# A change to a kernel

A Trainium2 kernel in raw Bass. Each change is traced through the code before it is run; then its result is given, and at the end why.

## The inputs

The reference program's inputs, by name, type and shape:

~~~text
x: float32 [3125, 64]
src: int32 [103125]
dst: int32 [103125]
edge_attr_16: float32 [103125, 16]
edge_attr_64: float32 [103125, 64]
edge_attr_9: float32 [103125, 9]
L0_gnn_W_in: float32 [64, 128]
L0_gnn_b_in: float32 [128]
L0_gnn_eW1: float32 [4, 256, 64]
L0_gnn_eb1: float32 [4, 64]
L0_gnn_eW2: float32 [4, 64, 64]
L0_gnn_eb2: float32 [4, 64]
L0_gnn_nW1: float32 [4, 192, 128]
L0_gnn_nb1: float32 [4, 128]
L0_gnn_nW2: float32 [4, 128, 128]
L0_gnn_nb2: float32 [4, 128]
L0_gnn_W_out: float32 [128, 64]
L0_gnn_b_out: float32 [64]
L1_gnn_Wq: float32 [64, 128]
L1_gnn_Cqk: float32 [64, 9, 128]
L1_gnn_Cv: float32 [64, 9, 128]
L1_gnn_k_w1: float32 [64, 64]
L1_gnn_k_b1: float32 [64]
L1_gnn_k_w2: float32 [64, 128]
L1_gnn_k_b2: float32 [128]
L1_gnn_v_w1: float32 [64, 64]
L1_gnn_v_b1: float32 [64]
L1_gnn_v_w2: float32 [64, 128]
L1_gnn_v_b2: float32 [128]
L1_gnn_W_out: float32 [128, 64]
L1_gnn_W_self: float32 [64, 64]
L1_gnn_gamma: float32 [64]
L1_gnn_beta: float32 [64]
L2_gnn_W1: float32 [144, 64]
L2_gnn_b1: float32 [64]
L2_gnn_W2: float32 [64, 64]
L2_gnn_b2: float32 [64]
L2_gnn_W3: float32 [128, 64]
L2_gnn_b3: float32 [64]
~~~

## The kernel

This version passes the check below. Parts that the changes do not touch are left out, as marked.

~~~python
from contextlib import ExitStack
import concourse.bass as bass
from concourse import mybir
ALU = mybir.AluOpType
ACT = mybir.ActivationFunctionType
AX = mybir.AxisListType
F32 = mybir.dt.float32
BF16 = mybir.dt.bfloat16
I32 = mybir.dt.int32
P = 128
N = 3125
NE = 103125
NB = -(-N // P)
NPAD = NB * P
W = 8
# ... lines 16 to 23 left out
GT = 4
GE = GT * P
PER = {"s": 1, "d": 1}
TILES = {o: groups(PER[o]) * PER[o] for o in "sd"}
G = TILES["d"] // GT
D = 64
# ... lines 30 to 32 left out
CH = 5
CHN = CH * P
HALF = CHN // 2
# ... lines 36 to 38 left out
A, S = 16, 9
H, HD = 8, 16
# ... lines 41 to 51 left out
KQ = 16
# ... lines 53 to 56 left out
PT = (NE + NB * NB * (P - 1)) // P
PT = -(-PT // W) * W
# ... lines 59 to 64 left out
class Signal:
    def __init__(self, nc, ctx, name):
        self.sem = ctx.enter_context(nc.semaphore("s_" + name))
        self.n = 0
    def at(self, ins, by=1):
        self.n += by
        ins.then_inc(self.sem, by)
# ... lines 72 to 74 left out
    def live(self, s):
        return not self.fixed or 0 <= self.t - s < self.n
    def has(self, s, lag):
        return not self.fixed or self.t - s - lag >= 0
    def i(self, s):
        return self.t - s if self.fixed else self.t * self.u + (self.j - s)
    def buf(self, s, n=2):
        return (self.j - s) % n
    def uses(self, s, n=2):
        return (self.t - s) // n + 1 if self.fixed else self.t * (self.u // n) + (self.j - s) // n + 1
def turns(eng, n, depth, lead, body, unroll=2):
    total = n + depth
    lead = -(-lead // unroll) * unroll
    loops = (n - 1 - lead) // unroll
    if loops < 2:
        lead, loops = total, 0
    for t in range(lead):
        body(Turn(n, unroll, t, t % unroll, True))
    if loops:
        with eng.Fori(lead // unroll, lead // unroll + loops) as r:
            for j in range(unroll):
                body(Turn(n, unroll, r, j, False))
        for t in range(lead + loops * unroll, total):
            body(Turn(n, unroll, t, t % unroll, True))
def build(nc, x_in, src_in, dst_in, ea16, ea64, ea9, L0_W_in, L0_b_in, L0_eW1, L0_eb1, L0_eW2, L0_eb2, L0_nW1,
# ... lines 100 to 102 left out
    with ExitStack() as ctx:
        signals = {}
        def sig(name):
            if name not in signals:
                signals[name] = Signal(nc, ctx, name)
            return signals[name]
        def sb(name, shape, dt=F32):
            return ctx.enter_context(nc.sbuf_tensor(name, shape, dt))
        def dram(name, shape, dt=F32):
            return nc.dram_tensor(name, shape, dt, kind="Internal").ap()
        PS = ctx.enter_context(nc.psum_tensor("psum", [P, 8 * 512], F32))
        bank = [PS[:, b * 512:(b + 1) * 512] for b in range(8)]
# ... lines 115 to 121 left out
        def step(ins):
            done.at(ins)
            dve.wait_ge(done.sem, done.n)
# ... lines 125 to 134 left out
        before = sb("before", [P, P])
# ... lines 136 to 163 left out
        def split_bias(row3, parts3, work):
            hi, mid, low, left = work
# ... lines 166 to 183 left out
        sq = sb("sq", [P, NB, D])
# ... lines 185 to 206 left out
        def tmp(name, shape, dt=F32):
            return pre.enter_context(nc.sbuf_tensor(name, shape, dt))
# ... lines 209 to 254 left out
        def ts(name, shape, dt=F32):
            return sorting.enter_context(nc.sbuf_tensor(name, shape, dt))
# ... lines 257 to 265 left out
        iota_ps, earlier = bank[2][:, 0:P], bank[2][:, P:2 * P]
# ... lines 267 to 424 left out
        def digits_of(k, s_):
# ... lines 426 to 428 left out
            dve.tensor_tensor(oh_lo[j][:], iota_ps.unsqueeze(1).broadcast_to([P, W, P]),
                              lo8[:, bass.ds(i * W, W)].unsqueeze(2).broadcast_to([P, W, P]), ALU.is_equal).then_inc(digits.sem, 1)
# ... lines 431 to 467 left out
            def turn(k):
                if k.live(0):
                    if k.has(0, 2):
                        dve.wait_ge(counted.sem, counted.n + k.i(0) - 1)
                    digits_of(k, 0)
# ... lines 473 to 477 left out
            def turn(k):
                if k.live(0):
                    i, j = k.i(0), k.buf(0)
                    pe.wait_ge(digits.sem, digits.n + i + 1)
                    pe.nop(nofuse=True)
                    for t in range(W):
                        ins = pe.matmul(bank[3][:, 0:NB], oh_lo[j][:, t, :], oh_hi[j][:, t, :], start=False, stop=True, skip_group_check=True)
                    ins.then_inc(counted.sem, 1)
# ... lines 486 to 494 left out
        def places_sp():
            def turn(k):
                if k.live(0):
                    i, j = k.i(0), k.buf(0)
                    if k.has(0, 2):
                        sp.wait_ge(turned_lo.sem, turned_lo.n + i - 1)
                        sp.nop(nofuse=True)
                    sp.dma_start(lo_bc[j][:], lorow[bass.ds(i * (W * P), W * P)].partition_broadcast(P)).then_inc(lo_in[j].sem, 16)
                    if k.has(0, 2):
                        sp.wait_ge(tie_set.sem, tie_set.n + i - 1)
                        sp.nop(nofuse=True)
                    sp.dma_start(node_bc[j][:], noderow[bass.ds(i * (W * P), W * P)].partition_broadcast(P)).then_inc(node_in[j].sem, 16)
# ... lines 507 to 509 left out
            def turn(k):
                if k.live(2):
                    i, j = k.i(2), k.buf(2)
                    pe.wait_ge(snapped.sem, snapped.n + i + 1)
                    pe.wait_ge(turned_lo.sem, turned_lo.n + i + 1)
                    if k.has(2, 1):
                        pe.wait_ge(picked.sem, picked.n + i * 3 - 2)
                    pe.nop(nofuse=True)
                    for t in range(W):
                        ins = pe.matmul(bank[5][:, t * NB:(t + 1) * NB], oh_loT[:, t * P:(t + 1) * P], snap[j][:, t * NB:(t + 1) * NB], start=True, stop=True)
                    ins.then_inc(gathered.sem, 1)
                if k.live(1):
                    i, j = k.i(1), k.buf(1)
                    pe.wait_ge(digits.sem, digits.n + i + 1)
                    if k.has(1, 1):
                        pe.wait_ge(snapped.sem, snapped.n + i)
                    pe.nop(nofuse=True)
                    pe.matmul(bank[4][:, 0:(W + 1) * NB], ident[:], snap[1 - j][:, W * NB:(W + 1) * NB].unsqueeze(1).broadcast_to([P, W + 1, NB]),
                              start=True, stop=True, skip_group_check=True)
                    for t in range(W):
                        ins = pe.matmul(bank[4][:, (t + 1) * NB:(W + 1) * NB], oh_lo[j][:, t, :],
                                        oh_hi[j][:, t, :].unsqueeze(1).broadcast_to([P, W - t, NB]), start=False, stop=True, skip_group_check=True)
                    ins.then_inc(prefixed.sem, 1)
            turns(pe, NT8, 2, 5, turn)
        def places_act():
            def turn(k):
                if k.live(1):
                    i, j = k.i(1), k.buf(1)
                    act.wait_ge(prefixed.sem, prefixed.n + i + 1)
                    if k.has(1, 2):
                        act.wait_ge(gathered.sem, gathered.n + i - 1)
                    act.copy(snap[j][:], bank[4][:, 0:(W + 1) * NB]).then_inc(snapped.sem, 1)
            turns(act, NT8, 2, 5, turn)
        def places_dve():
            def turn(k):
                if k.live(2):
# ... lines 546 to 554 left out
                    dve.tensor_tensor(pos8[:, bass.ds(i * W, W)], nrank[:], ties[j][:], ALU.add).then_inc(picked.sem, 1)
# ... lines 556 to 559 left out
                if k.live(1):
# ... lines 561 to 564 left out
                    dve.tensor_scalar(oh_loT[:], lo_bc[j][:], lane[:, 0:1], None, ALU.is_equal).then_inc(turned_lo.sem, 1)
                    if k.has(1, 1):
                        dve.wait_ge(tie_set.sem, tie_set.n + i)
                    dve.tensor_copy(nodec[:], node8[:, bass.ds(i * W, W)]).then_inc(column_set.sem, 1)
# ... lines 569 to 617 left out
        def transpose_nodes(src_t, dst_t):
# ... lines 619 to 627 left out
            def nodes_act():
                for i in range(NCH):
                    act.wait_ge(turned.sem, turned.n + i + 1)
                    act.copy(dst_t[:, i * CHN:(i + 1) * CHN], PS[0:D, i % 2 * 1024:i % 2 * 1024 + CHN]).then_inc(evicted.sem, 1)
# ... lines 632 to 683 left out
        def node_products(of, wide):
# ... lines 685 to 689 left out
            def products_dve():
                for i in range(NCH):
                    dve.wait_ge(product.sem, product.n + i + 1)
                    dve.tensor_tensor(
                        ptab[:, i * CH * D:(i + 1) * CH * D].rearrange("p (b f) -> p b f", f=D), out_of(i)[:, :, 0, :],
                        b1[:].unsqueeze(1).broadcast_to([P, CH, D]), ALU.add).then_inc(p_kept.sem, 1)
# ... lines 696 to 706 left out
            def products_act():
                for i in range(NCH):
# ... lines 709 to 711 left out
                    act.copy(rows_of[i % 2], out_of(i)[:, :, 1, :]).then_inc(evicted.sem, 1)
# ... lines 713 to 929 left out
        def pairs_pe(t):
# ... lines 931 to 969 left out
            if 0 <= u < NG16:
# ... lines 971 to 976 left out
                to = bank[4 + u % 2][:, 0:2 * W * NB]
# ... lines 978 to 988 left out
        whole, left = TILES["s"] // P, TILES["s"] % P
# ... lines 990 to 1058 left out
        def factor_act():
# ... lines 1060 to 1062 left out
            def turn(k):
# ... lines 1064 to 1076 left out
                if k.live(5):
# ... lines 1078 to 1082 left out
                    act.copy(eo[j][:, :, 0:OKV], PS[:, lo * 512:lo * 512 + EW * OKV].rearrange("p (t f) -> p t f", f=OKV)).then_inc(e_out.sem, 1)
# ... lines 1084 to 1089 left out
                if k.live(3):
# ... lines 1091 to 1094 left out
                    act.copy(einT[j][:], bank[0][0:D, 0:EW * P]).then_inc(e_turnT.sem, 1)
# ... lines 1096 to 1131 left out
        def net_buffers(of):
            stack = ctx.enter_context(ExitStack())
            def nb(name, shape, dt=F32):
                return stack.enter_context(nc.sbuf_tensor(f"{name}_{of}", shape, dt))
# ... lines 1136 to 1143 left out
        def edge_messages(o, local, feature=None, opening={}):
# ... lines 1145 to 1153 left out
            def messages_sp():
                def turn(k):
                    if k.live(0):
                        i, j = k.i(0), k.buf(0)
                        if k.has(0, 2):
                            sp.wait_ge(oht_set.sem, oht_set.n + i - 1)
                            sp.nop(nofuse=True)
                        sp.dma_start(kr[j][:], keyrow[o][bass.ds(i * (W * P), W * P)].partition_broadcast(P)).then_inc(keys_in[j].sem, 16)
                        if k.fixed and k.t == 2 and "sp" in opening:
                            opening["sp"]()
                        if feature:
                            if k.has(0, 2):
                                sp.wait_ge(fe_turned.sem, fe_turned.n + i - 1)
                                sp.nop(nofuse=True)
                            sp.dma_start(fe[j][:], slot_rows[:, bass.ds(i * (W * FD), W * FD)]).then_inc(feat_in[j].sem, 16)
                turns(sp, n, depth, lead, turn, AHEAD)
            def messages_pool():
                def turn(k):
                    if k.live(0):
                        i, j = k.i(0), k.buf(0, AHEAD)
                        pool.wait_ge(gi_set.sem, gi_set.n + i + 1)
                        if k.has(0, AHEAD):
                            pool.wait_ge(pre_done.sem, pre_done.n + i - (AHEAD - 1))
                        pool.nop(nofuse=True)
                        for c_ in range(W):
                            pool.indirect_dma_start(gx[j][:, c_, :], None, xr, bass.IndirectOffsetOnAxis(ap=gi[j][:, c_:c_ + 1], axis=0)).then_inc(rows_in[j].sem, 16)
                turns(pool, n, depth, lead, turn, AHEAD)
            def messages_pe():
                def turn(k):
# ... lines 1183 to 1209 left out
                    if k.live(4):
# ... lines 1211 to 1216 left out
                        for q in range(GT):
                            ins = pe.matmul(bank[2][:, q * P:(q + 1) * P], h1[:, q * P:(q + 1) * P], w2[:], start=False, stop=True,
                                            skip_group_check=True)
# ... lines 1220 to 1232 left out
            def messages_act():
                def turn(k):
                    if k.fixed and k.t == 5 and "act" in opening:
                        opening["act"]()
                    if k.live(4):
                        i, j = k.i(4), k.buf(4)
                        act.wait_ge(pre_turned.sem, pre_turned.n + i + 1)
                        if k.has(4, 1):
                            act.wait_ge(second.sem, second.n + i)
                        act.activation(h1[:], bank[1][:, :], ACT.Silu).then_inc(silu1.sem, 1)
                    if feature and k.live(3):
                        i, j = k.i(3), k.buf(3)
                        act.wait_ge(fe_turned.sem, fe_turned.n + i + 1)
                        if k.has(3, 1):
                            act.wait_ge(local_done.sem, local_done.n + i)
                        act.copy(feT[:], bank[4][0:4 * FD, 0:2 * P]).then_inc(fe_kept.sem, 1)
                    if k.live(4):
                        i, j = k.i(4), k.buf(4)
                        act.wait_ge(second.sem, second.n + i + 1)
                        if k.has(4, 2):
                            act.wait_ge(summed.sem, summed.n + i - 1)
                        act.activation(msg[j][:], bank[2][:, :], ACT.Silu).then_inc(silu2.sem, 1)
                turns(act, n, depth, lead, turn, AHEAD)
            def messages_dve():
                def turn(k):
                    if k.fixed and k.t == 7 and "dve" in opening:
                        opening["dve"]()
                    if k.live(0):
# ... lines 1261 to 1263 left out
                        dve.tensor_copy(gi[j][:], gidx[o][:, bass.ds(i * W, W)]).then_inc(gi_set.sem, 1)
                    if k.live(3):
# ... lines 1266 to 1269 left out
                        dve.tensor_scalar(oht[:], kr[j][:], lane[:, 0:1], None, ALU.is_equal).then_inc(oht_set.sem, 1)
                    if k.live(5):
# ... lines 1272 to 1274 left out
                        dve.tensor_tensor(
                            ohs[j][:], node_iota[:].unsqueeze(1).broadcast_to([P, W, P]),
                            key[o][:, bass.ds(i * W, W)].unsqueeze(2).broadcast_to([P, W, P]), ALU.is_equal).then_inc(oh_set.sem, 1)
# ... lines 1278 to 1330 left out
        def gather_p(i):
            bl = blocks_of(pe, "s", i)
            for t in range(W):
                ins = pe.matmul(bank[0][:, t * D:(t + 1) * D], oht[:, t * P:(t + 1) * P],
                                ptab[:, bass.ds(bl[t // PER["s"]] * D, D)], start=True, stop=True)
# ... lines 1336 to 1361 left out
        def node_stage(l, last):
# ... lines 1363 to 1365 left out
            next_ps = PS[:, 6 * 512:6 * 512 + CHN].rearrange("p (b k f) -> p b k f", b=CH, k=2)
            def stage_pe():
# ... lines 1368 to 1371 left out
                def first_of_two(i):
                    if i >= 2:
                        pe.wait_ge(z_silu.sem, z_silu.n + i - 1)
                    for k in range(2):
                        s_ = slice(i * CHN + k * HALF, i * CHN + (k + 1) * HALF)
                        to = bank[2 * (i % 2) + k][:, 0:HALF]
                        pe.matmul(to, m1a[:], hT[:, s_], start=True, stop=False)
                        ins = pe.matmul(to, m1b[:], aggT[:, s_], start=False, stop=True)
# ... lines 1380 to 1388 left out
                def products(i):
# ... lines 1390 to 1396 left out
                    for b in range(CH):
# ... lines 1398 to 1400 left out
                        else:
                            ins = pe.matmul(PS[:, 6 * 512 + b * P:6 * 512 + (b + 1) * P], h_, w1[:].rearrange("p k f -> p (k f)"), start=True, stop=True)
# ... lines 1403 to 1412 left out
            def stage_act():
                act.wait_ge(m_in.sem, m_in.n)
                def silu(i):
# ... lines 1416 to 1418 left out
                    of = PS[:, 2 * (i % 2) * 512:(2 * (i % 2) + 2) * 512].rearrange("p (k n) -> p k n", k=2)[:, :, 0:HALF]
                    act.activation(z1s[i % 2][:].rearrange("p (k n) -> p k n", k=2), of, ACT.Silu, bias=c1[:, 0:1]).then_inc(z_silu.sem, 1)
                def evict(i):
# ... lines 1422 to 1424 left out
                    act.copy(qsts[i % 2][:], next_ps[:, :, 1, :]).then_inc(evicted.sem, 1)
# ... lines 1426 to 1434 left out
            def stage_dve():
# ... lines 1436 to 1439 left out
                def h(i):
                    dve.wait_ge(z2_done.sem, z2_done.n + i + 1)
                    s_ = hT[:, i * CHN:(i + 1) * CHN].rearrange("p (k n) -> p k n", k=2)
                    dve.scalar_tensor_tensor(s_, halves(4), c2[:, 0:1], s_, ALU.add, ALU.add).then_inc(h_set.sem, 1)
                def keep(i):
                    dve.wait_ge(formed.sem, formed.n + i + 1)
                    dve.tensor_tensor(ptab[:, i * CH * D:(i + 1) * CH * D].rearrange("p (b f) -> p b f", f=D), next_ps[:, :, 0, :],
                                      b1[:].unsqueeze(1).broadcast_to([P, CH, D]), ALU.add).then_inc(p_kept.sem, 1)
                def add(i):
                    dve.wait_ge(formed.sem, formed.n + i + 1)
                    s_ = xn[:, i * CH:(i + 1) * CH, :]
                    dve.tensor_tensor(s_, s_, out_ps, ALU.add).then_inc(summed_up.sem, 1)
                    dve.wait_ge(summed_up.sem, summed_up.n + i + 1)
                    step(dve.tensor_tensor(s_, s_, b_out[:].unsqueeze(1).broadcast_to([P, CH, D]), ALU.add))
# ... lines 1454 to 1508 left out
        def chunk_banks(l):
            m = 0
            for h in range(2):
                ng = chunk_part(l, h)[1] // GT
# ... lines 1513 to 1515 left out
        def chunk_pe(l):
            pe.wait_ge(chunk_in.sem, chunk_in.n)
            kept = chunk_kept.n
            for m, h, g0, ng in chunk_banks(l):
# ... lines 1520 to 1522 left out
                for g in range(ng):
                    ins = pe.transpose(bank[4 + m % 4][0:GT * FD, g * P:(g + 1) * P],
                                       chunk[h][:, (g0 + g) * GT:(g0 + g + 1) * GT, :].rearrange("p t r -> p (t r)"), ident[:])
                chunk_turned.at(ins)
        def chunk_act(l):
            turned = chunk_turned.n - len(list(chunk_banks(l)))
            act.wait_ge(features_out.sem, features_out.n)
            for m, h, g0, ng in chunk_banks(l):
                act.wait_ge(chunk_turned.sem, turned + m + 1)
                chunk_kept.at(act.copy(turnedc[h][:, g0 * P:(g0 + ng) * P], bank[4 + m % 4][0:GT * FD, 0:ng * P]))
        def features_out_sp(l):
            sp.wait_ge(chunk_kept.sem, chunk_kept.n)
            sp.nop(nofuse=True)
            for h in range(2):
                t0, w = chunk_part(l, h)
                to = shT[:, t0 * P:(t0 + w) * P].rearrange("s (g t e) -> s t g e", t=GT, e=P)
                rows_out.at(sp.dma_start(slot_rows[:, t0 * FD:(t0 + w) * FD], chunk[h][:, 0:w, :].rearrange("p t r -> p (t r)")), 16)
                to_n = nodeT[1 + t0 * P:1 + (t0 + w) * P].rearrange("(a g t e) -> a t g e", a=1, t=GT, e=P)
                for t in range(GT):
                    features_out.at(sp.dma_start(to_n[:, t, :, :], turnedc[h][t * FD + F_NODE:t * FD + F_NODE + 1, 0:w // GT * P].rearrange("s (g e) -> s g e", e=P)), 16)
                    features_out.at(sp.dma_start(to[:, t, :, :], turnedc[h][t * FD + F_SH:t * FD + F_SH + S, 0:w // GT * P].rearrange("s (g e) -> s g e", e=P)), 16)
# ... lines 1544 to 1555 left out
        def t1(name, shape, dt=F32):
            return ctx1.enter_context(nc.sbuf_tensor(name, shape, dt))
# ... lines 1558 to 1604 left out
        def pair_scatter_pool(c):
# ... lines 1606 to 1609 left out
            pair_gone[j].at(pool.indirect_dma_start(
                pair_slots, bass.IndirectOffsetOnAxis(ap=pair_row[:, c:c + 1], axis=0), key["s"][:, c:c + 1], None,
                bounds_check=PT * P - 1, oob_is_err=False), 16)
# ... lines 1613 to 1625 left out
        sp.nop(nofuse=True)
# ... lines 1627 to 1634 left out
        def q_pe():
            for m in range(NY):
# ... lines 1637 to 1644 left out
                if m % 2 and i < NCH:
# ... lines 1646 to 1648 left out
                    for b in range(CH):
                        at = i % 2 * 1024 + b * P
                        ins = pe.matmul(PS[:, at:at + P], xT[:, i * CHN + b * P:i * CHN + (b + 1) * P], wq[:], start=True, stop=True)
                    ins.then_inc(product.sem, 1)
        def q_act():
            for i in range(NCH):
                act.wait_ge(product.sem, product.n + i + 1)
                at = i % 2 * 1024
                act.copy(qtab[:, i * CHN:(i + 1) * CHN], PS[:, at:at + CHN]).then_inc(evicted.sem, 1)
# ... lines 1658 to 1686 left out
        def t2(name, shape, dt=F32):
            return loop1.enter_context(nc.sbuf_tensor(name, shape, dt))
        gi1 = [t2(f"gi1{j}", [P, GT], I32) for j in range(2)]
        gx2 = [t2(f"gx2{j}", [P, GT, XW]) for j in range(AHEAD)]
        sh_last = [t2(f"sh_last{j}", [P, GT]) for j in range(2)]
        wkv = [t2(f"wkv{j}", [P, GT, WD]) for j in range(2)]
        shb = [t2(f"shb{j}", [P, KC, GE]) for j in range(2)]
        xT2 = [oh[:, j * GT:(j + 1) * GT, :].rearrange("p t e -> p (t e)") for j in range(2)]
        xa = [t2(f"xa{j}", [P, KC, GE]) for j in range(2)]
        oht1 = [oht[:, j * GE:(j + 1) * GE] for j in range(2)]
        kv = [t2(f"kv{j}", [P, GT, OKV]) for j in range(2)]
        qk = t2("qk", [P, GT, H * HD])
        att = [t2(f"att{j}", [P, GT * H]) for j in range(2)]
        join()
        names1 = (["gi1_set", "turned1", "xT_set", "xa_set", "sh_set", "gx_read", "q_here", "oht1_set", "qk_set", "att_set", "att_kept"]
                  + [f"{x}{p}" for x in ("main", "sum", "kv") for p in range(GT // 2)])
# ... lines 1703 to 1712 left out
        def logits_sp():
            def turn(k):
                if k.live(0):
                    i, j = k.i(0), k.buf(0)
                    upto(sp, "oht1_set", k, 0, 2)
                    sp.nop(nofuse=True)
                    sp.dma_start(kr[j][:, 0:GE], keyrow["d"][bass.ds(i * GE, GE)].partition_broadcast(P)).then_inc(keys_in1[j].sem, 16)
                    upto(sp, "xa_set", k, 0, 2)
                    sp.nop(nofuse=True)
                    for s_ in range(S - 1):
                        sp.dma_start(shb[j][s_ % 2 * D:(s_ % 2 + 1) * D, s_ // 2, :],
                                     shT[s_:s_ + 1, bass.ds(i * GE, GE)].rearrange("a n -> (a n)").partition_broadcast(D)).then_inc(feat_in1[j].sem, 16)
            turns(sp, G, depth1, lead1, turn, AHEAD)
        def logits_pool():
            def turn(k):
                if k.live(0):
                    i, j, r = k.i(0), k.buf(0), k.buf(0, AHEAD)
                    upto(pool, "gi1_set", k, 0)
                    upto(pool, "turned1", k, 0, AHEAD)
                    upto(pool, "gx_read", k, 0, AHEAD)
                    pool.nop(nofuse=True)
                    for t in range(GT):
                        pool.indirect_dma_start(gx2[r][:, t, :], None, xr2, bass.IndirectOffsetOnAxis(ap=gi1[j][:, t:t + 1], axis=0)).then_inc(rows_in1[r].sem, 16)
                    for c in range(SIDE * i, SIDE * (i + 1)):
                        pair_scatter_pool(c)
            pool.wait_ge(pair_set.sem, pair_set.n)
            turns(pool, G, depth1, G + depth1, turn, AHEAD)
            for c in range(SIDE * G, TW):
                pair_scatter_pool(c)
        def logits_pe():
# ... lines 1743 to 1753 left out
            def turn(k):
                main_x(k, 0)
                main_x(k, 1)
                if k.live(3):
                    i, j = k.i(3), k.buf(3)
                    upto(pe, "oht1_set", k, 3)
                    upto(pe, "qk_set", k, 3, 1)
                    pe.nop(nofuse=True)
                    bl = blocks_of(pe, "d", i, GT)
                    for t in range(GT):
                        ins = pe.matmul(bank[4][:, t * P:(t + 1) * P], oht1[j][:, t * P:(t + 1) * P], qtab[:, bass.ds(bl[t] * P, P)], start=True, stop=True)
                    ins.then_inc(s1["q_here"].sem, 1)
                if k.live(1):
                    i, j, r = k.i(1), k.buf(1), k.buf(1, AHEAD)
                    pe.wait_ge(rows_in1[r].sem, rows_in1[r].n + k.uses(1, AHEAD) * (16 * GT))
                    upto(pe, "xT_set", k, 1, 1)
                    pe.nop(nofuse=True)
                    for t in range(GT):
                        ins = pe.transpose(bank[0][0:D, t * P:(t + 1) * P], gx2[r][:, t, 0:D], ident[:])
                    ins.then_inc(s1["turned1"].sem, 1)
                main_x(k, 2)
                main_x(k, 3)
            turns(pe, G, depth1, lead1, turn, AHEAD)
        def logits_act():
            def turn(k):
                if k.live(4):
# ... lines 1780 to 1783 left out
                    act.dma_start(vtab[:, bass.ds(i * (GT * H * HD), GT * H * HD)].rearrange("p (t f) -> p t f", f=H * HD),
                                  kv[j][:, :, H * HD:OKV]).then_inc(v_out[j].sem, 16)
                if k.live(2):
# ... lines 1787 to 1790 left out
                    act.dma_start(wkv[j][:], wide_rows[:, bass.ds(i * GT, GT), :]).then_inc(wrows_in[j].sem, 16)
                if k.live(4):
# ... lines 1793 to 1795 left out
                    act.copy(attall[:, bass.ds(i * (GT * H), GT * H)], att[j][:]).then_inc(s1["att_kept"].sem, 1)
                if k.live(1):
# ... lines 1798 to 1800 left out
                    act.copy(xT2[j][0:D, :], bank[0][0:D, :])
                    act.copy(xT2[j][D:P, :], bank[0][0:D, :]).then_inc(s1["xT_set"].sem, 1)
            turns(act, G, depth1, lead1, turn, AHEAD)
        def logits_dve():
# ... lines 1805 to 1830 left out
            def turn(k):
                if k.live(0):
                    i, j = k.i(0), k.buf(0)
                    if k.has(0, 2):
                        r = k.buf(2, AHEAD)
                        dve.wait_ge(rows_in1[r].sem, rows_in1[r].n + k.uses(2, AHEAD) * (16 * GT))
                    dve.tensor_copy(gi1[j][:], gidx["d"][:, bass.ds(i * GT, GT)]).then_inc(s1["gi1_set"].sem, 1)
                factors(k, 1, 4)
                if k.live(4):
# ... lines 1840 to 1844 left out
                    dve.tensor_tensor(qk[:], kv[j][:, :, 0:H * HD], bank[4][:, :].rearrange("p (t f) -> p t f", t=GT), ALU.mult).then_inc(s1["qk_set"].sem, 1)
# ... lines 1846 to 1848 left out
                if k.live(3):
# ... lines 1850 to 1852 left out
                    dve.tensor_scalar(oht1[j], kr[j][:, 0:GE], lane[:, 0:1], None, ALU.is_equal).then_inc(s1["oht1_set"].sem, 1)
                if k.live(3):
                    i, j = k.i(3), k.buf(3)
                    dve.tensor_copy(sh_last[j][:], last_sh[:, bass.ds(i * GT, GT)]).then_inc(s1["sh_set"].sem, 1)
# ... lines 1857 to 1862 left out
            turns(dve, G, depth1, lead1, turn, AHEAD)
# ... lines 1864 to 1871 left out
        for j in range(AHEAD):
            rows_in1[j].n += 16 * GT * (G // AHEAD)
# ... lines 1874 to 1883 left out
        def t4(name, shape, dt=F32):
            return loop3.enter_context(nc.sbuf_tensor(name, shape, dt))
# ... lines 1886 to 1913 left out
        def rows1_act():
            for q in range(MQ // 4):
                act.wait_ge(rows_turned1.sem, rows_turned1.n + q + 1)
                act.copy(lrow[:, q * 4 * P:(q + 1) * 4 * P], bank[q % 4][:, :]).then_inc(rows_kept1.sem, 1)
# ... lines 1918 to 1930 left out
        def across(order):
            pe.wait_ge(done.sem, done.n)
            pe.nop(nofuse=True)
            for x in range(3):
                ins = pe.matmul(PS[0:1, 4 * 512 + x * P:4 * 512 + (x + 1) * P], ends[:, x:x + 1], ident[:], start=True, stop=True)
# ... lines 1936 to 1938 left out
            step(dve.tensor_copy(oht[0:1, 0:3 * P], PS[0:1, 4 * 512:4 * 512 + 3 * P]))
            for k in range(1, KQ):
                to, of = (k, k - 1) if order > 0 else (KQ - 1 - k, KQ - k)
                linked = to if order > 0 else of
                step(dve.tensor_tensor(ctmp[:], crow[:, :, of], erow[:, 2, :, of], ALU.add))
                step(dve.tensor_tensor(ctmp[:], ctmp[:], erow[:, 0, :, of], ALU.max))
                step(dve.tensor_tensor(crow[:, :, to], ctmp[:], erow[:, 1, :, linked], ALU.add))
# ... lines 1946 to 1960 left out
        def back1_dve():
            for q in range(MQ // 4):
                dve.wait_ge(back_turned.sem, back_turned.n + q + 1)
                for m in range(4):
                    a = by_tile[:, q * 4 + m, :, :]
                    ins = dve.tensor_tensor(a, a, bank[q % 4][:, m * P:(m + 1) * P].rearrange("p (h k) -> p h k", k=KQ), ALU.subtract)
                ins.then_inc(less_set.sem, 1)
        def exp_act():
            act.wait_ge(less_set.sem, less_set.n + MQ // 4)
            for c in range(4):
                part_ = attall[:, c * TILES["d"] * H // 4:(c + 1) * TILES["d"] * H // 4]
                act.activation(part_, part_, ACT.Exp).then_inc(ex_set.sem, 1)
# ... lines 1973 to 2001 left out
        def t3(name, shape, dt=F32):
            return loop2.enter_context(nc.sbuf_tensor(name, shape, dt))
# ... lines 2004 to 2015 left out
        def psum_of(j, t):
            b = 1 + 3 * j + t // 3
            return PS[:, b * 512 + t % 3 * AW:b * 512 + (t % 3 + 1) * AW]
        def sums_sp():
            def turn(k):
                if k.live(0):
                    i, r = k.i(0), k.buf(0, AHEAD)
                    upto(sp, "msg_set", k, 0, AHEAD)
                    sp.nop(nofuse=True)
                    sp.dma_start(v_in[r][:].rearrange("p t f -> p (t f)"), vtab[:, bass.ds(i * (W * H * HD), W * H * HD)]).then_inc(v_here[r].sem, 16)
            turns(sp, G2, depth2, lead2, turn, AHEAD)
        def sums_pe():
            def turn(k):
                if k.live(2):
                    i, j = k.i(2), k.buf(2)
                    upto(pe, "oh1_set", k, 2)
                    upto(pe, "msg_set", k, 2)
                    upto(pe, "exs", k, 2)
                    if k.has(2, 2):
                        pe.wait_ge(acc_set.sem, acc_set.n + (i - 1) * W)
                    pe.nop(nofuse=True)
                    for t in range(W):
                        ins = pe.matmul(psum_of(j, t), ohs2[j][:, t, :], msg1[j][:, t, :], start=True, stop=True)
                    ins.then_inc(s1["summed1"].sem, 1)
            turns(pe, G2, depth2, lead2, turn, AHEAD)
        def sums_act():
            def turn(k):
                if k.live(1):
                    i, j = k.i(1), k.buf(1)
                    upto(act, "summed1", k, 1, 2)
                    act.nop(nofuse=True)
                    act.copy(msg1[j][:, :, 0:H * (HD + 1)].rearrange("p t (h d) -> p t h d", h=H)[:, :, :, HD],
                             attall[:, bass.ds(i * (W * H), W * H)].rearrange("p (t h) -> p t h", h=H)).then_inc(s1["exs"].sem, 1)
            turns(act, G2, depth2, lead2, turn, AHEAD)
        def sums_dve():
            def turn(k):
                if k.live(1):
                    i, j, r = k.i(1), k.buf(1), k.buf(1, AHEAD)
                    upto(dve, "summed1", k, 1, 2)
                    dve.tensor_tensor(
                        ohs2[j][:], node_iota[:].unsqueeze(1).broadcast_to([P, W, P]),
                        key["d"][:, bass.ds(i * W, W)].unsqueeze(2).broadcast_to([P, W, P]), ALU.is_equal).then_inc(s1["oh1_set"].sem, 1)
                    dve.wait_ge(v_here[r].sem, v_here[r].n + k.uses(1, AHEAD) * 16)
                    dve.tensor_tensor(
                        msg1[j][:, :, 0:H * (HD + 1)].rearrange("p t (h d) -> p t h d", h=H)[:, :, :, 0:HD],
                        v_in[r][:].rearrange("p t (h d) -> p t h d", h=H),
                        attall[:, bass.ds(i * (W * H), W * H)].rearrange("p (t h) -> p t h", h=H).unsqueeze(3).broadcast_to([P, W, H, HD]),
                        ALU.mult).then_inc(s1["msg_set"].sem, 1)
                if k.live(3):
                    i, j = k.i(3), k.buf(3)
                    upto(dve, "summed1", k, 3)
                    dve.nop(nofuse=True)
                    for t, b in enumerate(blocks_of(dve, "d", i)):
                        a = (acc, acc_odd)[t % 2][:, bass.ds(b * AW, AW)]
                        if t >= 2 or k.has(3, 1):
                            dve.wait_ge(acc_set.sem, acc_set.n + i * W + t - 1)
                            dve.nop(nofuse=True)
                        dve.tensor_tensor(a, a, psum_of(j, t), ALU.add).then_inc(acc_set.sem, 1)
            turns(dve, G2, depth2, lead2, turn, AHEAD)
# ... lines 2075 to 2090 left out
        def update1_dve():
            step(dve.tensor_tensor(acc[:], acc[:], acc_odd[:], ALU.add))
            dve.tensor_copy(deg[:], av[:, :, AW - 1])
            for i in range(NCH):
# ... lines 2095 to 2099 left out
                for b in range(CH):
                    ins = dve.tensor_tensor(
                        upd[:, b * P:(b + 1) * P].rearrange("p (h d) -> p h d", h=H), a4[:, b, :, 0:HD],
                        den[:, b * H:(b + 1) * H].unsqueeze(2).broadcast_to([P, H, HD]), ALU.mult)
# ... lines 2104 to 2109 left out
        def update1_pe():
            for i in range(NCH):
# ... lines 2112 to 2115 left out
                for b in range(CH):
                    ins = pe.transpose(PS[:, b * P:(b + 1) * P], upd[:, b * P:(b + 1) * P], ident[:])
# ... lines 2118 to 2126 left out
        def update1_act():
            for i in range(NCH):
# ... lines 2129 to 2131 left out
                act.copy(updT[:], PS[:, 0:CHN]).then_inc(evicted.sem, 1)
# ... lines 2133 to 2148 left out
        step(dve.tensor_tensor(att_o[:], att_o[:], mu[:].unsqueeze(1).broadcast_to(across), ALU.subtract))
        step(dve.tensor_scalar(att_o[:, NB - 1, :], att_o[:, NB - 1, :], real[:, 0:1], None, ALU.mult))
        step(dve.tensor_tensor(sq[:], att_o[:], att_o[:], ALU.mult))
        step(dve.tensor_reduce(part[:], sq[:].rearrange(by_f), AX.X, ALU.add))
# ... lines 2153 to 2161 left out
        step(dve.tensor_tensor(att_o[:], att_o[:], part[:].unsqueeze(1).broadcast_to(across), ALU.mult))
        step(dve.tensor_tensor(att_o[:], att_o[:], beta[:].unsqueeze(1).broadcast_to(across), ALU.add))
        step(dve.tensor_tensor(xn[:], xn[:], att_o[:], ALU.add))
        layernorm(xn)
        ctx1.close()
        net, gi, gx, msg, h1, pre_s, aggT, ohs = net_buffers("l2")
        fe = [sb(f"fe{j}", [P, W * FD]) for j in range(2)]
        feT = sb("feT", [4 * FD, 2 * P])
        qst_c = sb("qst_c", [P, CH, D])
        dinv = sb("dinv", [P, NB])
        some = sb("some", [P, NB])
        pair_val = sb("pair_val", [P, PT])
        pair_int = sb("pair_int", [P, PT], I32)
        pair_from, pair_to = sb("pair_from", [P, PT]), sb("pair_to", [P, PT])
# ... lines 2176 to 2182 stand in the diff
        zero_b = sb("zero_b", [1, 512], BF16)
        step(dve.memset(aggT[:], 0.0))
        transpose_nodes(xn, xT)
        node_products(xT, w1n)
        def degrees():
            dve.memset(zero_b[:], 0.0)
            dve.tensor_scalar(some[:], deg[:], 0.0, None, ALU.is_gt)
            var_done.at(dve.tensor_scalar(dinv[:], deg[:], 1.0, None, ALU.max))
            act.wait_ge(var_done.sem, var_done.n)
            sd_done.at(act.activation(dinv[:], dinv[:], ACT.Sqrt))
# ... lines 2193 to 2195 left out
        def gather_p_features(i):
            bl = blocks_of(pe, "d", i)
            for c_ in range(2):
                for half in range(2):
                    at = (2 * c_ + half) * P
                    pe.matmul(bank[0][:, at:at + P], feT[:, c_ * P:(c_ + 1) * P], w1e[half],
                              start=at == 0, stop=True, skip_group_check=True)
            for t in range(W):
                ins = pe.matmul(bank[0][:, t * D:(t + 1) * D], oht[:, t * P:(t + 1) * P],
                                ptab[:, bass.ds(bl[t // PER["d"]] * D, D)], start=False, stop=True, skip_group_check=True)
# ... lines 2206 to 2213 left out
        def pairs_split_dve():
            dve.wait_ge(pair_in.sem, pair_in.n)
            for val, whole_, high, low in ((pair_val, pair_int, pair_from, pair_to), (blk_val, blk_int, blk_from, blk_to)):
                bits = 7 if val is pair_val else 10
                step(dve.tensor_copy(whole_[:], val[:]))
                if bits == 7:
                    step(dve.tensor_scalar(pair_val[:].bitcast(I32), whole_[:], bits, None, ALU.logical_shift_right))
                    step(dve.tensor_copy(high[:], pair_val[:].bitcast(I32)))
                    step(dve.tensor_scalar(whole_[:], whole_[:], P - 1, None, ALU.bitwise_and))
                    step(dve.tensor_copy(low[:], whole_[:]))
# ... lines 2224 to 2231 stand in the diff
        def update2_dve():
            def bias(i):
                dve.wait_ge(product.sem, product.n + i + 1)
                dve.tensor_tensor(qs[i % 2][:], bank[i % 2][:, 0:CH * D].rearrange("p (b f) -> p b f", f=D),
                                  b3[:].unsqueeze(1).broadcast_to([P, CH, D]), ALU.add).then_inc(biased.sem, 1)
            def add(i):
                dve.wait_ge(silu_done.sem, silu_done.n + i + 1)
                s_ = xn[:, i * CH:(i + 1) * CH, :]
                step(dve.tensor_tensor(s_, s_, qs[i % 2][:], ALU.add))
            bias(0)
# ... lines 2242 to 2251 left out
                    pe.matmul(o, xT[:, mine], w3a, start=True, stop=False)
                    ins = pe.matmul(o, aggT[:, mine], w3b, start=False, stop=True)
                ins.then_inc(product.sem, 1)
        def update2_act():
            for i in range(NCH):
                act.wait_ge(biased.sem, biased.n + i + 1)
                act.activation(qs[i % 2][:], qs[i % 2][:], ACT.Silu).then_inc(silu_done.sem, 1)
        update2_dve()
        update2_pe()
        update2_act()
# ... lines 2262 to 2347 stand in the diff
        result.at(sp.dma_start(out[0:(NB - 1) * P, :].rearrange("(b p) f -> p b f", p=P), xn[:, 0:NB - 1, :]), 16)
        result.at(sp.dma_start(out[(NB - 1) * P:N, :], xn[0:N - (NB - 1) * P, NB - 1, :]), 16)
        sp.wait_ge(result.sem, result.n)
        sp.nop(nofuse=True)
        join()
IN = ["x", "src", "dst", "edge_attr_16", "edge_attr_64", "edge_attr_9",
      "L0_gnn_W_in", "L0_gnn_b_in", "L0_gnn_eW1", "L0_gnn_eb1", "L0_gnn_eW2", "L0_gnn_eb2", "L0_gnn_nW1",
      "L0_gnn_nb1", "L0_gnn_nW2", "L0_gnn_nb2", "L0_gnn_W_out", "L0_gnn_b_out", "L1_gnn_Wq", "L1_gnn_Cqk",
      "L1_gnn_Cv", "L1_gnn_k_w1", "L1_gnn_k_b1", "L1_gnn_k_w2", "L1_gnn_k_b2", "L1_gnn_v_w1", "L1_gnn_v_b1",
# ... lines 2357 to 2372 left out
~~~

## The check

Each version is built for the chip and then run in the instruction-level simulator with its race detector on. The run must end, and the outputs must be finite and agree with the reference within bounds. A version can fail by a data race, a semaphore race, a deadlock, NaN or inf, wrong values, a read of memory that it has not written, or a refusal by the build. The simulator fills memory that was never written with NaN and refuses most reads of bytes that still belong to an earlier tile. The race detector takes semaphore waits and drains, with what follows from them, as order. Queue order serves between TensorE's matmuls and transposes, except in the row-tile case below; on another engine it does not order a compute instruction's write after an earlier compute instruction's read, whatever the distance. It also counts as data races, when nothing orders them, two engines on one PSUM bank and 32-partition quadrant, reads included; two matmuls from different row tiles of one tiling mode into one bank and quadrant; and two Pool instructions in which different Q7 cores both read or both write the same 16 partitions, the cores being counted from each operand's start partition. A wait on an engine's compute instruction covers its earlier compute instructions. Most reads of SBUF or PSUM bytes last written under another tensor's name are refused, padding included.

## Change 1, to the kernel above

~~~diff
--- before.py
+++ after.py
@@ -2176,7 +2176,7 @@
         blk_val = sb("blk_val", [1, PT])
         blk_int = sb("blk_int", [1, PT], I32)
         blk_from, blk_to = sb("blk_from", [1, PT], I32), sb("blk_to", [1, PT], I32)
-        x_parts = sb("x_parts", [P, 3, NB * D], BF16)
+        x_parts = sb("x_parts", [P, NB, 3, D], BF16)
         from_hot = [sb(f"from_hot{j}", [P, W, P], BF16) for j in range(2)]
         to_hot = [sb(f"to_hot{j}", [P, W, P], BF16) for j in range(2)]
         links = [sb(f"links{j}", [P, W, P], BF16) for j in range(2)]
@@ -2224,8 +2224,8 @@
                 else:
                     step(dve.tensor_scalar(high[:], whole_[:], 1023, None, ALU.bitwise_and))
                     step(dve.tensor_scalar(low[:], whole_[:], bits, None, ALU.logical_shift_right))
-                    step(dve.tensor_scalar(high[:], high[:], D, None, ALU.mult))
-                    step(dve.tensor_scalar(low[:], low[:], D, None, ALU.mult))
+                    step(dve.tensor_scalar(high[:], high[:], 3 * D, None, ALU.mult))
+                    step(dve.tensor_scalar(low[:], low[:], 2 * D, None, ALU.mult))
         edge_messages("d", gather_p_features, feature=True, opening={"chunk": degrees, "sp": pairs_in_sp, "dve": pairs_split_dve})
         biased, silu_done = sig("biased"), sig("silu_done")
         qs = [qst, qst_c]
@@ -2262,86 +2262,102 @@
         for x in (product, biased, silu_done):
             x.n += NCH
         layernorm(xn)
-        cv3 = PS[:, 0:NB * D].rearrange("p (b f) -> p b f", f=D)
+        cv3 = PS[:, 0:NB * 2 * D].rearrange("p (b k f) -> p b k f", k=2, f=D)
         dinv_b = dinv[:].unsqueeze(2).broadcast_to([P, NB, D])
         meet()
-        n3 = PT // W
-        names3 = ("from_set", "to_set", "linked", "link_kept", "applied")
-        from_set, to_set, linked, link_kept, applied = (sig(x) for x in names3)
-        parts_set = sig("parts_set")
-        depth3, lead3 = 3, 4
+        n3, U = PT // W, W // GT
+        hots_set, linked, link_kept, applied = sig("hots_set"), sig("linked"), sig("link_kept"), sig("applied")
+        parts_set, cols_set = sig("parts_set"), sig("cols_set")
+        depth3, lead3 = 2, 4
         def conv_parts_dve():
             flat = "p b f -> p (b f)"
             left = ptab[:]
+            left3 = left.rearrange("p (b f) -> p b f", f=D)
             step(dve.tensor_tensor(sq[:], xn[:], dinv_b, ALU.mult))
-            step(dve.tensor_copy(x_parts[:, 0, :], sq[:].rearrange(flat)))
-            step(dve.tensor_tensor(left, sq[:].rearrange(flat), x_parts[:, 0, :], ALU.subtract))
-            step(dve.tensor_copy(x_parts[:, 1, :], left))
-            parts_set.at(dve.tensor_tensor(x_parts[:, 2, :], left, x_parts[:, 1, :], ALU.subtract))
+            step(dve.tensor_copy(x_parts[:, :, 0, :], sq[:]))
+            step(dve.tensor_tensor(left3, sq[:], x_parts[:, :, 0, :], ALU.subtract))
+            step(dve.tensor_copy(x_parts[:, :, 1, :], left3))
+            parts_set.at(dve.tensor_tensor(x_parts[:, :, 2, :], left3, x_parts[:, :, 1, :], ALU.subtract))
         def conv_dve():
             def turn(k):
                 if k.live(0):
                     i, j = k.i(0), k.buf(0)
                     if k.has(0, 2):
-                        dve.wait_ge(linked.sem, linked.n + i - 1)
+                        dve.wait_ge(linked.sem, linked.n + (i - 1) * U)
                     dve.tensor_tensor(
                         from_hot[j][:], node_iota[:].unsqueeze(1).broadcast_to([P, W, P]),
-                        pair_from[:, bass.ds(i * W, W)].unsqueeze(2).broadcast_to([P, W, P]), ALU.is_equal).then_inc(from_set.sem, 1)
+                        pair_from[:, bass.ds(i * W, W)].unsqueeze(2).broadcast_to([P, W, P]), ALU.is_equal)
                     dve.tensor_tensor(
                         to_hot[j][:], node_iota[:].unsqueeze(1).broadcast_to([P, W, P]),
-                        pair_to[:, bass.ds(i * W, W)].unsqueeze(2).broadcast_to([P, W, P]), ALU.is_equal).then_inc(to_set.sem, 1)
+                        pair_to[:, bass.ds(i * W, W)].unsqueeze(2).broadcast_to([P, W, P]), ALU.is_equal).then_inc(hots_set.sem, 1)
             turns(dve, n3, depth3, lead3, turn)
         def conv_pe():
-            for b in range(4):
+            for b in range(7):
                 pe.matmul(bank[b][:, :], zero_b[0:1, 0:P], zero_b[:], start=True, stop=True, skip_group_check=True)
             pe.wait_ge(parts_set.sem, parts_set.n)
-            def blocks(row_, i):
-                return nc.values_load_multi_w_load_instructions(
-                    row_[0:1, bass.ds(i * W, W)], engines=[pe.engine], min_val=0, max_val=(NB - 1) * D,
+            pe.nop(nofuse=True)
+            x_flat = x_parts[:].rearrange("p b k f -> p (b k f)")
+            def blocks(i, h):
+                return [nc.values_load_multi_w_load_instructions(
+                    row_[0:1, bass.ds(i * W + h * GT, GT)], engines=[pe.engine], min_val=0, max_val=most,
                     skip_runtime_bounds_check_because="a tile's blocks are clamped to the last block")[1]
+                    for row_, most in ((blk_from, (NB - 1) * 3 * D), (blk_to, (NB - 1) * 2 * D))]
+            def link(k, q):
+                i, j = k.i(1), k.buf(1)
+                if q == 0:
+                    pe.wait_ge(hots_set.sem, hots_set.n + i + 1)
+                if q or k.has(1, 1):
+                    pe.wait_ge(link_kept.sem, link_kept.n + i * U + q)
+                pe.nop(nofuse=True)
+                for t in range(GT):
+                    ins = pe.matmul(bank[7][:, t * P:(t + 1) * P], from_hot[j][:, q * GT + t, :], to_hot[j][:, q * GT + t, :], start=True, stop=True)
+                ins.then_inc(linked.sem, 1)
+            def apply(k, s_, q, of, to):
+                i, j = k.i(s_), k.buf(s_)
+                if not k.live(1):
+                    pe.wait_ge(link_kept.sem, link_kept.n + (i + 1) * U)
+                    pe.nop(nofuse=True)
+                for t in range(GT):
+                    of_tile_ = links[j][:, q * GT + t, :]
+                    pe.matmul(PS[:, bass.ds(to[t], 2 * D)], of_tile_, x_flat[:, bass.ds(of[t], 2 * D)], start=False, stop=True, skip_group_check=True)
+                    ins = pe.matmul(PS[:, D:][:, bass.ds(to[t], D)], of_tile_, x_flat[:, 2 * D:][:, bass.ds(of[t], D)],
+                                    start=False, stop=True, skip_group_check=True)
+                ins.then_inc(applied.sem, 1)
+            def turn(k):
+                if k.live(2):
+                    of, to = blocks(k.i(2), 1)
+                if k.live(1):
+                    link(k, 0)
+                if k.live(2):
+                    apply(k, 2, 1, of, to)
+                if k.live(1):
+                    of, to = blocks(k.i(1), 0)
+                    link(k, 1)
+                    apply(k, 1, 0, of, to)
+            turns(pe, n3, depth3, lead3, turn)
+        def conv_act():
             def turn(k):
                 if k.live(1):
                     i, j = k.i(1), k.buf(1)
-                    pe.wait_ge(from_set.sem, from_set.n + i + 1)
-                    pe.wait_ge(to_set.sem, to_set.n + i + 1)
-                    if k.has(1, 2):
-                        pe.wait_ge(link_kept.sem, link_kept.n + i - 1)
-                    pe.nop(nofuse=True)
-                    for t in range(W):
-                        at = (4 + 2 * j) * 512 + t * P
-                        ins = pe.matmul(PS[:, at:at + P], from_hot[j][:, t, :], to_hot[j][:, t, :], start=True, stop=True)
-                    ins.then_inc(linked.sem, 1)
-                if k.live(3):
-                    i, j = k.i(3), k.buf(3)
-                    pe.wait_ge(link_kept.sem, link_kept.n + i + 1)
-                    pe.nop(nofuse=True)
-                    of, to = blocks(blk_from, i), blocks(blk_to, i)
-                    for t in range(W):
-                        for part_ in range(3):
-                            ins = pe.matmul(PS[:, bass.ds(to[t], D)], links[j][:, t, :], x_parts[:, part_, bass.ds(of[t], D)],
-                                            start=False, stop=True, skip_group_check=True)
-                    ins.then_inc(applied.sem, 1)
-            turns(pe, n3, depth3, lead3, turn)
-        def conv_act():
-            def turn(k):
-                if k.live(2):
-                    i, j = k.i(2), k.buf(2)
-                    act.wait_ge(linked.sem, linked.n + i + 1)
-                    if k.has(2, 2):
-                        act.wait_ge(applied.sem, applied.n + i - 1)
-                    at = (4 + 2 * j) * 512
-                    act.copy(links[j][:, 0:GT, :], PS[:, at:at + 512].rearrange("p (t e) -> p t e", e=P))
-                    act.copy(links[j][:, GT:W, :], PS[:, at + 512:at + 1024].rearrange("p (t e) -> p t e", e=P)).then_inc(link_kept.sem, 1)
+                    for q in range(U):
+                        act.wait_ge(linked.sem, linked.n + i * U + q + 1)
+                        if k.has(1, 2):
+                            act.wait_ge(applied.sem, applied.n + (i - 2) * U + q + 1)
+                        act.copy(links[j][:, q * GT:(q + 1) * GT, :], bank[7][:, :].rearrange("p (t e) -> p t e", e=P)).then_inc(link_kept.sem, 1)
             turns(act, n3, depth3, lead3, turn)
         conv_parts_dve()
         conv_dve()
         conv_pe()
         conv_act()
-        for x in names3:
-            sig(x).n += n3
+        hots_set.n += n3
+        cols_set.n += 2 * n3
+        for x in (linked, link_kept, applied):
+            x.n += n3 * U
+        cv_sb = sq[:]
         dve.wait_ge(applied.sem, applied.n)
-        cv_sb = sq[:]
-        step(dve.tensor_tensor(cv_sb, cv3, dinv_b, ALU.mult))
+        step(dve.tensor_copy(cv_sb, cv3[:, :, 0, :]))
+        step(dve.tensor_tensor(cv_sb, cv_sb, cv3[:, :, 1, :], ALU.add))
+        step(dve.tensor_tensor(cv_sb, cv_sb, dinv_b, ALU.mult))
         step(dve.tensor_tensor(xn[:], xn[:], cv_sb, ALU.add))
         layernorm(xn)
         result = sig("keys_out")
~~~

### Trace

1. Inventory of the diff.
 - `x_parts` changes from `[P, 3, NB * D]` to `[P, NB, 3, D]`, BF16.
 - `pairs_split_dve`: `high` is scaled by 3·D = 192 and `low` by 2·D = 128 (`blk_from`, `blk_to`).
 - `cv3` becomes PS columns 0..3199 viewed as (b, k=2, f).
 - Semaphores: `from_set` and `to_set` go, `hots_set` and `cols_set` come, `depth3` becomes 2, and U = W // GT = 2.
 - `conv_parts_dve`: new views of `x_parts` and `ptab`.
 - `conv_dve`: one increment per pair of one-hots, and a new `linked` wait.
 - `conv_pe`: seven banks zeroed, links go to bank 7 in halves, two matmuls per tile.
 - `conv_act`: two half copies from bank 7.
 - Tail: counters, then a copy, an add and a multiply.

2. Sizes. `x_parts` holds 25·3·64 = 4800 bf16 per partition before and after, so SBUF does not grow. PT = 182500 // 128 = 1425, rounded up to 1432, so n3 = 179. `cv3` spans 25·128 = 3200 fp32, which is banks 0 to 5 and columns 0..127 of bank 6. Bank 7 is left for the links.

3. Do the indices agree with the layout? Block b starts at 192·b in `x_flat`. A 2·D read takes parts 0 and 1, and `x_flat[:, 2 * D:][:, bass.ds(of[t], D)]` starts at 192·b + 128, part 2. For b = 24 the low read ends at 4608 + 128 + 64 = 4800, exactly the end. The output starts at 128·b: 128 columns give k=0 (high) and k=1 (middle), and `PS[:, D:]` adds the low part to k=1. A 128-column span at a multiple of 128 never crosses a 512-column bank. The largest end is 3072 + 128 = 3200. The bounds 24·192 and 24·128 match the new factors, and products up to 4608 are exact in fp32.

4. `conv_parts_dve`. `sq`, `left3` and `x_parts[:, :, k, :]` are all [128, 25, 64]. Each result is stepped before its reader: high is written, `left3` reads it, middle is written, and the last subtract reads `left3` and middle. `parts_set.at(...)` sits on the last instruction, so it covers all three parts. Every part is written under the name `x_parts` before PE's first read, which follows `pe.wait_ge(parts_set.sem, parts_set.n)`. The added `pe.nop(nofuse=True)` holds that wait ahead of the register loads of `blk_from` and `blk_to`, which DVE wrote earlier still, in steps.

5. Zeroing and accumulation bits. `for b in range(7)` writes a full bank each time with start=True, so banks 0 to 6 hold zero with the bits set over 128 partitions. The Trainium skill's PSUM page says a matmul without `first_mm` adds where the bit is set, so every later start=False matmul adds. Could a link matmul's start=True clear those bits? The zero region is only its own 2 KiB bank, here bank 7. Four start=True matmuls share bank 7 but none accumulates later, so overwriting is enough.

6. PE, first trips.
 - t=0: nothing is live.
 - t=1, item 0: `link(k, 0)` waits hots_set ≥ 1; has(1,1) is false; linked becomes 1. Blocks are loaded for half 0. `link(k, 1)` waits link_kept ≥ 1, and linked becomes 2. `apply(k, 1, 0)` reads links[0][:, 0:4], covered by that link_kept ≥ 1; applied becomes 1.
 - t=2: blocks for item 0 half 1. `link(k, 0)` for item 1 waits hots_set ≥ 2 and link_kept ≥ 2. `apply(k, 2, 1)` reads links[0][:, 4:8], covered by the 2; applied becomes 2. Then `link(k, 1)` waits link_kept ≥ 3, and `apply` for item 1 half 0 makes applied 3.
 So `apply` of (i, q) brings applied to 2i + q + 1, and `link` of (i, q) brings linked to the same figure.

7. Middle and last trips. The loop covers t = 4..177 (87 trips of two). At item i its links wait for 2i and 2i + 1 half copies, as in the first trips. Buffers: at t=101, j=1 gives buf(1)=0 for item 100 and buf(2)=1 for item 99, matching their parity. At t=180 only live(2) holds, with i=178. `if not k.live(1)` then waits link_kept ≥ 358, which stands in for the missing link's wait. Totals are 358 for linked, link_kept and applied, equal to `n3 * U`.

8. ACT against PE. Can bank 7 be touched by both at once? ACT reads half (i, q) only after linked ≥ 2i + q + 1, and the next link waits for that copy's increment, so write and read alternate. PE's applies between them stay in banks 0 to 6. Can ACT overwrite links still being read? For i=2 it waits applied ≥ q + 1, which is apply (0, q), the reader of the same half. For items 0 and 1 these buffers have no earlier reader in the loop.

9. Does this form a waiting cycle? At t=3 PE's link of item 2 half 1 waits link_kept ≥ 5. That copy needs linked ≥ 5, issued just before in the same turn, and applied ≥ 1, reached at t=1. The half 1 copy needs applied ≥ 2, reached at t=2. In general ACT needs applies from two items back, already issued ahead of the blocked link. DVE for item i waits linked ≥ 2(i − 1), the end of item i − 2's links, issued earlier too. No cycle closes.

10. DVE one-hots. `from_hot` lost its own increment. `hots_set` sits on `to_hot`, the next DVE instruction, and a wait on a compute instruction covers earlier compute instructions of that engine, so PE sees both. For i=2 the wait linked ≥ 2 covers both link halves of item 0 reading buffer 0, and it also orders the second write after the first.

11. Unused name. `cols_set` is never incremented or waited for in the printed lines after its creation, and its counter bump feeds nothing printed. The semaphore names number six before and six after. The live register values per load fall from 16 to 8.

12. Tail. `dve.wait_ge(applied.sem, applied.n)` asks for 358, the last apply. The copy reads k=0, then the add has one SBUF and one PSUM input, which respects the VectorE limit of one PSUM tensor input in the Trainium skill's PSUM page. `sq` was last read inside a stepped subtract, so its reuse is ordered. The three steps give (high + middle + low)·dinv, the same sum as the former single accumulator. The lines of `layernorm` are left out. PE's last wait covers ACT's final bank 7 copy, and the step waits cover the `cv3` reads on DVE.

13. Weighing. The riskiest access is the single bank 7 shared by PE writes and ACT reads, closed by `pe.wait_ge(link_kept.sem, link_kept.n + i * U + q)` with ACT's `linked` wait. The early read of links in `apply` is closed by the same wait in the preceding link. No fault remains in the printed lines; the version is expected to run through with matching values.

Verdict before the run: it passes the check (chance of passing: 90 in 100).

### Result

The version passed the check. It also gave the right result on a Trainium2 chip.

## Why change 1 passed

A near version failed with a data race:

~~~text
PsumBankConflict: PSUM bank conflict (core 0): Activation READ(psum) and the earlier PE WRITE(psum) both use PSUM bank 7, partitions 0-31, and nothing orders them: the earlier instruction is PE instruction #26100 and engine Activation is only synchronized with PE instructions through #26098.
Prior Instruction I-51090 :  PE Matmult out=[dt.float32@psum_set+3968:[[4096, 128], [1, 128]]] in=[dt.bfloat16@to_hot0_set+384:[[1024, 128], [1, 128]], dt.bfloat16@from_hot0_set+384:[[1024, 128], [1, 128]]] start_tensor_calc=True stop_tensor_calc=True tile_size=(128, 128) tile_position=(0, 0)  update:S[s_linked]++1
[cut]
~~~

From that version to this one:

~~~diff
--- before.py
+++ after.py
@@ -2266,5 +2266,5 @@
         dinv_b = dinv[:].unsqueeze(2).broadcast_to([P, NB, D])
         meet()
-        n3, U = PT // W, W // 2
+        n3, U = PT // W, W // GT
         hots_set, linked, link_kept, applied = sig("hots_set"), sig("linked"), sig("link_kept"), sig("applied")
         parts_set, cols_set = sig("parts_set"), sig("cols_set")
@@ -2292,6 +2292,4 @@
                         pair_to[:, bass.ds(i * W, W)].unsqueeze(2).broadcast_to([P, W, P]), ALU.is_equal).then_inc(hots_set.sem, 1)
             turns(dve, n3, depth3, lead3, turn)
-        def link_at(u):
-            return PS[:, 7 * 512 + u % 2 * 2 * P:7 * 512 + (u % 2 + 1) * 2 * P]
         def conv_pe():
             for b in range(7):
@@ -2300,34 +2298,41 @@
             pe.nop(nofuse=True)
             x_flat = x_parts[:].rearrange("p b k f -> p (b k f)")
-            def blocks(row_, i, most):
-                return nc.values_load_multi_w_load_instructions(
-                    row_[0:1, bass.ds(i * W, W)], engines=[pe.engine], min_val=0, max_val=most,
+            def blocks(i, h):
+                return [nc.values_load_multi_w_load_instructions(
+                    row_[0:1, bass.ds(i * W + h * GT, GT)], engines=[pe.engine], min_val=0, max_val=most,
                     skip_runtime_bounds_check_because="a tile's blocks are clamped to the last block")[1]
+                    for row_, most in ((blk_from, (NB - 1) * 3 * D), (blk_to, (NB - 1) * 2 * D))]
+            def link(k, q):
+                i, j = k.i(1), k.buf(1)
+                if q == 0:
+                    pe.wait_ge(hots_set.sem, hots_set.n + i + 1)
+                if q or k.has(1, 1):
+                    pe.wait_ge(link_kept.sem, link_kept.n + i * U + q)
+                pe.nop(nofuse=True)
+                for t in range(GT):
+                    ins = pe.matmul(bank[7][:, t * P:(t + 1) * P], from_hot[j][:, q * GT + t, :], to_hot[j][:, q * GT + t, :], start=True, stop=True)
+                ins.then_inc(linked.sem, 1)
+            def apply(k, s_, q, of, to):
+                i, j = k.i(s_), k.buf(s_)
+                if not k.live(1):
+                    pe.wait_ge(link_kept.sem, link_kept.n + (i + 1) * U)
+                    pe.nop(nofuse=True)
+                for t in range(GT):
+                    of_tile_ = links[j][:, q * GT + t, :]
+                    pe.matmul(PS[:, bass.ds(to[t], 2 * D)], of_tile_, x_flat[:, bass.ds(of[t], 2 * D)], start=False, stop=True, skip_group_check=True)
+                    ins = pe.matmul(PS[:, D:][:, bass.ds(to[t], D)], of_tile_, x_flat[:, 2 * D:][:, bass.ds(of[t], D)],
+                                    start=False, stop=True, skip_group_check=True)
+                ins.then_inc(applied.sem, 1)
             def turn(k):
                 if k.live(2):
-                    of, to = blocks(blk_from, k.i(2), (NB - 1) * 3 * D), blocks(blk_to, k.i(2), (NB - 1) * 2 * D)
-                for q in range(U):
-                    if k.live(1):
-                        i, j = k.i(1), k.buf(1)
-                        if q == 0:
-                            pe.wait_ge(hots_set.sem, hots_set.n + i + 1)
-                        if q >= 2 or k.has(1, 1):
-                            pe.wait_ge(link_kept.sem, link_kept.n + i * U + q - 1)
-                        pe.nop(nofuse=True)
-                        for t in range(2):
-                            ins = pe.matmul(link_at(q)[:, t * P:(t + 1) * P], from_hot[j][:, 2 * q + t, :], to_hot[j][:, 2 * q + t, :],
-                                            start=True, stop=True)
-                        ins.then_inc(linked.sem, 1)
-                    if k.live(2):
-                        i, j = k.i(2), k.buf(2)
-                        if q == 0:
-                            pe.wait_ge(link_kept.sem, link_kept.n + (i + 1) * U)
-                            pe.nop(nofuse=True)
-                        for t in (2 * q, 2 * q + 1):
-                            pe.matmul(PS[:, bass.ds(to[t], 2 * D)], links[j][:, t, :], x_flat[:, bass.ds(of[t], 2 * D)],
-                                      start=False, stop=True, skip_group_check=True)
-                            ins = pe.matmul(PS[:, D:][:, bass.ds(to[t], D)], links[j][:, t, :], x_flat[:, 2 * D:][:, bass.ds(of[t], D)],
-                                            start=False, stop=True, skip_group_check=True)
-                        ins.then_inc(applied.sem, 1)
+                    of, to = blocks(k.i(2), 1)
+                if k.live(1):
+                    link(k, 0)
+                if k.live(2):
+                    apply(k, 2, 1, of, to)
+                if k.live(1):
+                    of, to = blocks(k.i(1), 0)
+                    link(k, 1)
+                    apply(k, 1, 0, of, to)
             turns(pe, n3, depth3, lead3, turn)
         def conv_act():
@@ -2339,5 +2344,5 @@
                         if k.has(1, 2):
                             act.wait_ge(applied.sem, applied.n + (i - 2) * U + q + 1)
-                        act.copy(links[j][:, 2 * q:2 * q + 2, :], link_at(q).rearrange("p (t e) -> p t e", e=P)).then_inc(link_kept.sem, 1)
+                        act.copy(links[j][:, q * GT:(q + 1) * GT, :], bank[7][:, :].rearrange("p (t e) -> p t e", e=P)).then_inc(link_kept.sem, 1)
             turns(act, n3, depth3, lead3, turn)
         conv_parts_dve()
~~~

The easiest place to break is bank 7. PE writes every link there and Activation reads every link from there, and the PSUM page of the Trainium skill counts two engines in one bank and quadrant as a collision even on disjoint columns.

In this version a link group fills the whole bank. `pe.wait_ge(link_kept.sem, link_kept.n + i * U + q)` asks for every earlier half copy before PE writes again: item 0 half 1 needs 1, item 1 half 0 needs 2, item 2 half 1 needs 5. In the other direction Activation waits for `linked` at i * U + q + 1. The engines therefore alternate in bank 7, and the applies between them stay in columns 0 to 3199.

The near version split bank 7 into two halves with `link_at` and waited for `link_kept.n + i * U + q - 1`, only `if q >= 2 or k.has(1, 1)`. One copy could still be reading while PE wrote the other half. The message names a PE write at psum offset 3968 = 7 * 512 + 384, from `to_hot0` + 384, which is tile 3, q = 1. The Activation read is not printed; likely it is the copy of the q = 0 half, which waits for the link group before that write.

The trace in hindsight. Step 8 decided it: PE's next write to bank 7 waits for the copy, and the copy waits for the links. Steps 6 and 7 supply the counts, which recount correctly: 87 loop trips over t = 4..177, 358 half copies, and link_kept ≥ 358 at t = 180. Step 4's claim that the nop holds the wait ahead of the register loads rested on builder behaviour that is not printed. Step 12 noted that the `layernorm` lines are left out, and `meet()` is not printed either. The simulator pass settles these doubts for the checker, and the separate chip run gave the right result. The trace named no second fault.

To carry over. When a PSUM link buffer is shared by PE writes and Activation reads, check that the writer's wait covers every earlier copy out of that bank and quadrant: two column halves of one bank and quadrant are not two buffers.
